# A change to a kernel

A Trainium2 kernel in raw Bass. Each change is traced through the code before it is run; then its result is given, and at the end why.

## The inputs

From the reference program:

~~~python
kernel_name = 'mk_adaln_d1_jaxref_r2_1c199f'
~~~

The reference program's inputs, by name, type and shape:

~~~text
L0_attn_x: float32 [1, 8192, 512]
L0_attn_Wq: float32 [1024, 512]
L0_attn_Wk: float32 [1024, 512]
L0_attn_Wv: float32 [1024, 512]
L0_attn_Wo: float32 [512, 1024]
L0_attn_Wg: float32 [1024, 512]
L0_attn_Wog: float32 [1024, 512]
L0_attn_Wd: float32 [16, 512]
L0_attn_bd: float32 [16]
L0_attn_norm_w: float32 [1024]
L0_ffn_W_r: float32 [512, 512]
L0_ffn_W_k: float32 [512, 512]
L0_ffn_W_v: float32 [512, 512]
L0_ffn_mu_r: float32 [512]
L0_ffn_mu_k: float32 [512]
L0_c: float32 [1, 512]
L0_wmod: float32 [512, 3072]
~~~

## The kernel

This version passes the check below. Parts that the changes do not touch are left out, as marked.

~~~python
from contextlib import ExitStack
import concourse.bass as bass
from concourse import mybir
F32 = mybir.dt.float32
F32R = mybir.dt.float32r
ALU = mybir.AluOpType
ACT = mybir.ActivationFunctionType
P = 128
DM = 512
HID = 1024
H = 16
DH = HID // H
TOK = 8192
CH = 128
NC = 2
T = NC * CH
NT = TOK // T
KD = DM // P
NP = HID // P
LN_EPS = 1e-5
RMS_EPS = 1.1920928955078125e-07
SA, CA, GA, SB, CB, GB = range(6)
def hold(eng, sem, value):
    if isinstance(value, int) and value <= 0:
        return
    eng.wait_ge(sem, value)
def signals(nc, ctx, prefix, names):
    return {n: ctx.enter_context(nc.semaphore(f"{prefix}_{n}")) for n in names.split()}
def three_passes(nc, out, w_hi, w_lo, x_hi, x_lo, first, last):
    nc.tensor.matmul(out, w_hi, x_hi, start=first, stop=False)
    nc.tensor.matmul(out, w_hi, x_lo, start=False, stop=False)
    return nc.tensor.matmul(out, w_lo, x_hi, start=False, stop=last)
def norm_parts(nc, ctx, name, sets):
    n = {"s": signals(nc, ctx, name, "x stats mv var_eps rstd xn")}
    for part, shape in (("x", [P, NC, DM]), ("stats", [P, sets, NC, 6]), ("mv", [P, sets, NC, 2]),
                        ("var_eps", [P, sets, NC]), ("rstd", [P, sets, NC])):
        n[part] = ctx.enter_context(nc.sbuf_tensor(f"{name}_norm_{part}", shape, F32))
    return n
def prepare(nc, t, jobs, name, norm=None, x_first=None, first=None):
    NS, NB = 4, 4
    is_mod = [len(job) == 2 for job in jobs]
    scales = [not m and job[1] is not None for m, job in zip(is_mod, jobs)]
    before = lambda flags, n: sum(flags[:n])
    banks_before = lambda n: 4 * (n - before(is_mod, n))
    with ExitStack() as ctx:
        stage = [ctx.enter_context(nc.sbuf_tensor(f"{name}_stage{n}", [P, 4, 512], F32)) for n in range(NS)]
        scaled = ctx.enter_context(nc.sbuf_tensor(f"{name}_scaled", [P, 4, 512], F32))
        sign = ctx.enter_context(nc.sbuf_tensor(f"{name}_sign", [P, 4, KD], F32))
        sums = ctx.enter_context(nc.sbuf_tensor(f"{name}_sums", [P, 2, 512], F32))
        bank = [ctx.enter_context(nc.psum_tensor(f"{name}_ps{n}", [P, 512], F32)) for n in range(NB)]
        mod_ps = [ctx.enter_context(nc.psum_tensor(f"{name}_mod{n}", [P, 512], F32)) for n in range(2)]
        s = signals(nc, ctx, name, "turned hi lo scaled read sum mod_out gate step "
                    "small filled masks exp one silu wd wd_hi mu")
        loaded = [ctx.enter_context(nc.semaphore(f"{name}_loaded{n}")) for n in range(NS)]
        if first:
            NV = 2 * KD + NP
            wd_rows = ctx.enter_context(nc.sbuf_tensor("wd_rows", [H, DM], F32))
            vec_rows = ctx.enter_context(nc.sbuf_tensor("vec_rows", [NV, P], F32))
            c_col = ctx.enter_context(nc.sbuf_tensor("c_col", [P, KD], F32))
            silu = ctx.enter_context(nc.sbuf_tensor("silu", [P, 3, KD], F32))
            wd_ps = ctx.enter_context(nc.psum_tensor("wd_ps", [P, 512], F32))
        block = ctx.enter_context(nc.Block())
        @block.sync
        def _(sp):
            for n, job in enumerate(jobs):
                if n >= NS:
                    m = n - NS
                    if scales[m]:
                        sp.wait_ge(s["scaled"], before(scales, m + 1))
                    else:
                        sp.wait_ge(s["read"], m + 1)
                sp.dma_start(stage[n % NS][:, :, :], job[0]).then_inc(loaded[n % NS], 16)
# ... lines 73 to 82 left out
        def _(pe):
            if first:
                pe.wait_ge(s["masks"], 1)
            for n, job in enumerate(jobs):
# ... lines 87 to 95 left out
                if scales[n]:
                    pe.wait_ge(s["scaled"], before(scales, n + 1))
                else:
                    pe.wait_ge(loaded[n % NS], 16 * (n // NS + 1))
                src = scaled if scales[n] else stage[n % NS]
                for k in range(4):
                    m = banks_before(n) + k
# ... lines 103 to 116 left out
        def bank_ready(eng, n, k):
            if k < 3:
                eng.wait_ge(s["turned"], 3 * (n - before(is_mod, n)) + k + 1)
            else:
                eng.wait_ge(s["read"], n + 1)
        @block.gpsimd
        def _(pool):
# ... lines 124 to 136 left out
            for n, job in enumerate(jobs):
                if scales[n]:
# ... lines 139 to 144 left out
                    for r in range(4):
                        last = nc.gpsimd.tensor_scalar(scaled[:, r, :], stage[n % NS][:, r, :], job[1][:, r:r + 1],
                                                       1.0, ALU.mult, ALU.mult)
                    last.then_inc(s["scaled"], 1)
        @block.scalar
        def _(act):
# ... lines 151 to 154 left out
            for n, job in enumerate(jobs):
                if is_mod[n]:
                    continue
                for k, (hi, _, col_scale) in enumerate(job[2]):
                    m = banks_before(n) + k
                    bank_ready(act, n, k)
                    if col_scale is None:
                        nc.scalar.copy(hi, bank[m % NB][:, :]).then_inc(s["hi"], 1)
                    else:
                        nc.scalar.activation(hi, bank[m % NB][:, :], ACT.Copy, scale=col_scale).then_inc(s["hi"], 1)
        @block.vector
        def _(dve):
            if first:
# ... lines 168 to 175 left out
                dve.wait_ge(s["one"], 2)
                nc.vector.tensor_tensor(t["silu_c"][:, :], c_col[:, :], silu[:, 2, :], ALU.mult).then_inc(s["silu"], 1)
            def finish_mod(n):
                v, m = jobs[n][1], before(is_mod, n)
# ... lines 180 to 184 left out
                if v in (CA, CB):
                    nc.vector.tensor_scalar(t["ca1" if v == CA else "cb1"][:, :], g, 1.0, None, ALU.add)
                if v in (GA, GB):
                    nc.vector.tensor_scalar(sign[:, 0, :], g, 0.0, 2.0, ALU.is_ge, ALU.mult)
                    nc.vector.scalar_tensor_tensor(out=sign[:, 1, :], in0=g, scalar=-1.0, in1=g, op0=ALU.mult,
                                                   op1=ALU.max).then_inc(s["step"], 1)
                    dve.wait_ge(s["step"], 2 * gates + 1)
                    nc.vector.tensor_scalar(sign[:, 2, :], sign[:, 1, :], 0.25, None, ALU.max)
                    nc.vector.tensor_scalar(sign[:, 3, :], sign[:, 0, :], -1.0, None, ALU.add).then_inc(s["step"], 1)
                    dve.wait_ge(s["step"], 2 * gates + 2)
                    nc.vector.tensor_tensor(t["ga" if v == GA else "gb"][:, :], sign[:, 2, :], sign[:, 3, :],
                                            ALU.mult).then_inc(s["gate"], 1)
                    dve.wait_ge(s["gate"], gates + 1)
            unfinished = None
            for n, job in enumerate(jobs):
# ... lines 200 to 211 left out
                if n == 4 and norm:
                    dve.wait_ge(norm["s"]["rstd"], 1)
                    for c in range(NC):
                        nc.vector.tensor_scalar(norm["x"][:, c, :], norm["x"][:, c, :], norm["mv"][:, 0, c, 0:1],
                                                norm["rstd"][:, 0, c:c + 1], ALU.subtract,
                                                ALU.mult).then_inc(norm["s"]["xn"], 1)
                if is_mod[n]:
                    m = before(is_mod, n)
                    dve.wait_ge(loaded[n % NS], 16 * (n // NS + 1))
                    for k in range(KD):
                        rows, weight = stage[n % NS][:, k, :], t["silu_c"][:, k:k + 1]
                        if k == 0:
                            if first:
                                dve.wait_ge(s["silu"], 1)
                            nc.vector.tensor_scalar(sums[:, m % 2, :], rows, weight, None, ALU.mult).then_inc(s["sum"], 1)
                        else:
                            dve.wait_ge(s["sum"], KD * m + k)
                            nc.vector.scalar_tensor_tensor(out=sums[:, m % 2, :], in0=rows, scalar=weight, in1=sums[:, m % 2, :],
                                                           op0=ALU.mult, op1=ALU.add).then_inc(s["sum"], 1)
                    if unfinished is not None:
                        finish_mod(unfinished)
                    unfinished = n
                    continue
                if unfinished is not None:
                    finish_mod(unfinished)
                    unfinished = None
                for k, (hi, lo, col_scale) in enumerate(job[2]):
                    m = banks_before(n) + k
                    dve.wait_ge(s["hi"], m + 1)
                    if col_scale is None:
                        nc.vector.tensor_tensor(lo, bank[m % NB][:, :], hi.bitcast(F32),
                                                ALU.subtract).then_inc(s["lo"], 1)
                    else:
                        nc.vector.scalar_tensor_tensor(out=lo, in0=bank[m % NB][:, :], scalar=col_scale,
                                                       in1=hi.bitcast(F32), op0=ALU.mult,
                                                       op1=ALU.subtract).then_inc(s["lo"], 1)
                if n == 1 and first:
# ... lines 249 to 257 left out
                    dve.wait_ge(s["mu"], 1)
                    nc.vector.tensor_scalar(t["one_minus_mu"][:, :, :], t["mu"][:, :, :], -1.0, 1.0, ALU.mult, ALU.add)
KINDS = "gqk"
VZ = (512 + H) // 2
USES = [(kind, b) for b in range(4) for kind in KINDS] + [("v", b) for b in range(4)]
USES += [(kind, b) for b in range(4, NP) for kind in KINDS] + [("v", 4), ("v", 5)]
BY_ACT = [u for u in USES if u[0] != "k"]
NU, NA = len(USES), len(BY_ACT)
def attention_pass(nc, t, W, norm, x_v, o_v, h_v, cum_v, cum_b):
    with ExitStack() as ctx:
        def sb(name, shape, dt=F32):
            return ctx.enter_context(nc.sbuf_tensor(name, shape, dt))
        def ps(name, shape):
            return ctx.enter_context(nc.psum_tensor(name, shape, F32))
# ... lines 272 to 278 left out
        o = sb("o", [P, 2, NC, CH])
        prob = sb("prob", [P, 2, 4, CH])
        g_raw = sb("g_raw", [P, NC * H])
        sb("q_filler", [P, 16])
# ... lines 283 to 295 left out
        psB = ps("psB", [P, 2, 4, CH])
        psS, psX, psN = psB[:, :, 0:2, :], psB[:, 0, 2:4, :], psB[0:2 * NC * H, 1, 2, :]
        psQ = ps("psQ", [P, 4, CH])
        psI, psK = psQ[:, 0:2, :], psQ[:, 2:4, :]
# ... lines 300 to 303 left out
        s = signals(nc, ctx, "a", "xT hT h_hi h_lo h_kept zb softin e1 l soft g_raw cum w_new n_turned n_out n_rows "
                 "cur proj by_act k e mask score prob kT kw inc mid state held ready gla inter o zero")
        s.update(norm["s"])
        store = [ctx.enter_context(nc.semaphore(f"a_store{n}")) for n in range(2)]
        spread = [ctx.enter_context(nc.semaphore(f"a_spread{n}")) for n in range(4)]
        grow = [ctx.enter_context(nc.semaphore(f"a_grow{n}")) for n in range(2)]
        block = ctx.enter_context(nc.Block())
        def evacuated(eng, i, u):
            if u < 0:
                i, u = i - 1, u + NU
                if isinstance(i, int) and i < 0:
                    return
            kind, b = USES[u]
            if kind == "k":
                hold(eng, s["k"], NP * i + b + 1)
            else:
                hold(eng, s["by_act"], NA * i + BY_ACT.index(USES[u]) + 1)
        def proj_done(i, use):
            return NU * i + USES.index(use) + 1
        def act_done(i, use):
            return NA * i + BY_ACT.index(use) + 1
        def spread_rows(sp, i, p):
            hold(sp, s["e"], NP * i + p - 3)
            sp.dma_start(cum_rows[:, p % 4, :, :].rearrange("p (c h) t -> p c h t", c=NC),
                         cum_b[i, 0, :, 2 * p:2 * p + 2, :].unsqueeze(0).to_broadcast([P, NC, 2, CH])
                         ).then_inc(spread[p % 4], 16)
        def grow_rows(sp, i, p):
            hold(sp, s["inter"], NP * i + p - 1)
            for h in range(2):
                sp.dma_start(grown[h * DH:(h + 1) * DH, p % 2, :, :],
                             cum_b[i, 1, :, 2 * p + h, :].unsqueeze(0).to_broadcast([DH, NC, CH])
                             ).then_inc(grow[p % 2], 16)
# ... lines 336 to 357 left out
                if p == 0 and proj:
                    sp.wait_ge(s["h_lo"], KD * (i + 1))
                    for part, h in enumerate((h_hi, h_lo)):
                        sp.dma_start(h_v[i, :, part, :, :], h[:, :, :].bitcast(F32)).then_inc(s["h_kept"], 16)
        @block.sync
        def _(sp):
            sp_tile(sp, 0, False, True, True)
            sp_tile(sp, 1, True, True, True)
            with sp.Fori(2, NT - 1) as i:
                sp_tile(sp, i, True, True, True)
            sp_tile(sp, NT - 1, True, True, False)
            sp_tile(sp, NT, True, False, False)
            for n in range(2):
                sp.wait_ge(store[n], 16 * NP // 2 * NT)
            sp.wait_ge(s["h_kept"], 32 * NT)
        def project(i, kind, b, pe):
            u = USES.index((kind, b))
            bank = psJ[u % 2]
            evacuated(pe, i, u - 2)
            for k in range(KD):
                if u == 0:
                    pe.wait_ge(s["h_lo"], KD * i + k + 1)
                if kind == "v":
                    c, at, n = (b // 2, b % 2 * VZ, VZ) if b < 4 else (b - 4, 0, 512)
                    hh, hl = (a[:, k, c * CH:(c + 1) * CH] for a in (h_hi, h_lo))
                    wh, wl = (a[:, k, at:at + n] for a in W["v0" if b < 4 else "v1"])
                    last = three_passes(nc, bank[:, 0:n], hh, hl, wh, wl, k == 0, k == KD - 1)
                else:
                    wh, wl = (a[:, k, b * P:(b + 1) * P] for a in W[kind])
                    last = three_passes(nc, bank[:, 0:T], wh, wl, h_hi[:, k, :], h_lo[:, k, :], k == 0, k == KD - 1)
            last.then_inc(s["proj"], 1)
        def turn_x(pe, n):
            pe.wait_ge(s["xn"], NC * (n + 1))
            hold(pe, s["hT"], KD * n)
            hold(pe, s["w_new"], n)
            for k in range(KD):
                for c in range(NC):
                    last = nc.tensor.transpose(psT[:, k, c * CH:(c + 1) * CH], x[:, c, k * P:(k + 1) * P],
                                               t["ident"][:, :])
                last.then_inc(s["xT"], 1)
        def weigh_v(pe, n, p):
            pe.wait_ge(s["prob"], n + 1)
            hold(pe, s["o"], n)
            for c in range(NC):
                for h in range(2):
                    last = nc.tensor.matmul(psO[h * DH:(h + 1) * DH, c, :],
                                            v[:, c, p * P + h * DH:p * P + (h + 1) * DH],
                                            prob[:, p % 2, 2 * h + c, :], start=True, stop=True,
                                            tile_position=(0, h * DH))
            last.then_inc(s["gla"], 1)
        def pe_tile(pe, i, gla, proj, prep, opens=False):
            j = i - 1
            for p in range(NP):
                n = NP * j + p
                if gla:
                    pe.wait_ge(s["k"], n + 1)
                    hold(pe, s["prob"], n)
                    if p == 7 and proj:
                        pe.wait_ge(s["n_out"], i + 1)
                    for c in range(NC):
                        last = nc.tensor.transpose(psX[:, c, :], kg[:, p, c * CH:(c + 1) * CH], t["ident"][:, :])
                    last.then_inc(s["kT"], 1)
                if p == 6 and proj:
                    pe.wait_ge(s["g_raw"], i + 1)
                    for n3, m in enumerate(("upto", "after", "ones")):
                        last = nc.tensor.matmul(psC[:, n3 * NC * H:(n3 + 1) * NC * H], t[m][:, :], g_raw[:, :],
                                                start=True, stop=True)
                    last.then_inc(s["cum"], 1)
                if p == 0 and gla:
                    project(j, "v", 4, pe)
                if p > 0 and proj:
                    project(i, "g", p - 1, pe)
                if gla:
                    if p > 0 or not opens:
                        weigh_v(pe, n - 1, (p - 1) % NP)
                    pe.wait_ge(s["kw"], n + 1)
                    hold(pe, s["inter"], n)
                    pe.wait_ge(s["by_act"], act_done(j, ("q", p)))
                    pe.wait_ge(s["by_act"], act_done(j, ("v", 5 if p > 3 else 3)))
                    for c in range(NC):
                        for h in range(2):
                            r = slice(h * DH, (h + 1) * DH)
                            last = nc.tensor.matmul(psK[r, c, r], kw[:, c, r],
                                                    v[:, c, p * P + h * DH:p * P + (h + 1) * DH],
                                                    start=True, stop=True, tile_position=(0, h * DH))
                    last.then_inc(s["inc"], 1)
                    for c in range(NC):
                        for b in range(2):
                            for h in range(2):
                                r, rows = slice(h * DH, (h + 1) * DH), slice(b * DH, (b + 1) * DH)
                                last = nc.tensor.matmul(psS[rows, h, c, :], kg[r, p, c * CH + b * DH:c * CH + (b + 1) * DH],
                                                        q[r, p, c * CH:(c + 1) * CH], start=True, stop=True,
                                                        tile_position=(h * DH, b * DH))
                    last.then_inc(s["score"], 1)
                    nc.tensor.matmul(psI[:, 0, :], state[:, p, :], q[:, p, 0:CH], start=True,
                                     stop=True).then_inc(s["held"], 1)
                if p == 0 and gla:
                    project(j, "v", 5, pe)
                if p > 0 and proj:
                    project(i, "q", p - 1, pe)
                    if p == 6:
                        pe.wait_ge(s["w_new"], i + 1)
                    project(i, "k", p - 1, pe)
                if gla:
                    pe.wait_ge(s["state"], n + 1)
                    nc.tensor.matmul(psI[:, 1, :], mid[:, :], q[:, p, CH:T], start=True,
                                     stop=True).then_inc(s["ready"], 1)
                if p == 4 and proj:
                    for b in range(4):
                        project(i, "v", b, pe)
                if p == 6 and proj:
                    nc.tensor.transpose(psN, w_new[:, 0:2, :].rearrange("p a b -> p (a b)"),
                                        t["ident"][:, :]).then_inc(s["n_turned"], 1)
                if p == 6 and prep:
                    turn_x(pe, i + 1)
            if proj:
                for kind in KINDS:
                    project(i, kind, NP - 1, pe)
        @block.tensor
        def _(pe):
            turn_x(pe, 0)
            pe_tile(pe, 0, False, True, True)
            pe_tile(pe, 1, True, True, True, True)
            with pe.Fori(2, NT - 1) as i:
                pe_tile(pe, i, True, True, True)
            pe_tile(pe, NT - 1, True, True, False)
            pe_tile(pe, NT, True, False, False)
            weigh_v(pe, NP * NT - 1, NP - 1)
        def affine_h(act, n):
            hold(act, s["h_lo"], KD * n)
            for k in range(KD):
                act.wait_ge(s["xT"], KD * n + 2 * (k // 2) + 2)
                nc.scalar.activation(hT[:, k, :], psT[:, k, :], ACT.Identity, bias=t["mod"][:, SA, k:k + 1],
                                     scale=t["ca1"][:, k:k + 1]).then_inc(s["hT"], 1)
        def round_h(act, i):
            act.wait_ge(s["hT"], KD * (i + 1))
            hold(act, s["proj"], NU * i)
            hold(act, s["h_kept"], 32 * i)
            for k in range(KD):
                nc.scalar.copy(h_hi[:, k, :], hT[:, k, :]).then_inc(s["h_hi"], 1)
        def copy_v(act, i, b):
            bank = psJ[USES.index(("v", b)) % 2]
            act.wait_ge(s["proj"], proj_done(i, ("v", b)))
            hold(act, s["gla"], NP * (i - 1) + (4 if b < 4 else 8))
            if b >= 4:
                last = nc.scalar.copy(v[:, b - 4, 512:HID], bank[:, :])
            elif b % 2 == 0:
                last = nc.scalar.copy(v[:, b // 2, 0:VZ], bank[:, 0:VZ])
            else:
                nc.scalar.copy(v[:, b // 2, VZ:512], bank[:, 0:512 - VZ])
                last = nc.scalar.copy(zt[:, 0, b // 2, :], bank[:, 512 - VZ:VZ])
            last.then_inc(s["by_act"], 1)
        def copy_g(act, i, b):
            act.wait_ge(s["proj"], proj_done(i, ("g", b)))
            hold(act, s["k"], NP * i + b - 1)
            nc.scalar.activation(gate[:, b % 2, :], psJ[USES.index(("g", b)) % 2][:, 0:T], ACT.Tanh,
                                 scale=0.5).then_inc(s["by_act"], 1)
        def softplus(act, i):
            act.wait_ge(s["softin"], i + 1)
            nc.scalar.activation(zt[:, 0, :, :], zt[:, 2, :, :], ACT.Exp).then_inc(s["e1"], 1)
            act.wait_ge(s["e1"], i + 1)
            nc.scalar.activation(zt[:, 2, :, :], zt[:, 0, :, :], ACT.Ln, bias=1.0).then_inc(s["l"], 1)
        def copy_q(act, i, b):
            act.wait_ge(s["proj"], proj_done(i, ("q", b)))
            hold(act, s["ready"], NP * (i - 1) + b + 1)
            nc.scalar.copy(q[:, b, :], psJ[USES.index(("q", b)) % 2][:, 0:T]).then_inc(s["by_act"], 1)
        def turn_decay(act, i):
            act.wait_ge(s["cum"], i + 1)
            hold(act, s["cur"], i)
            nc.scalar.activation(w_new[:, 0, :], psC[:, 0:NC * H], ACT.Copy, scale=-1.0)
            nc.scalar.activation(w_new[:, 1:4, :], psC.rearrange("p (a b) -> p a b", a=3),
                                 ACT.Exp).then_inc(s["w_new"], 1)
        def act_tile(act, i, gla, proj, prep):
            j = i - 1
            for p in range(NP):
                n = NP * j + p
                if gla:
                    act.wait_ge(s["mask"], n + 1)
                    hold(act, s["gla"], n - 1)
                    if p == 0:
                        act.wait_ge(s["cur"], i)
                    for c in range(NC):
                        for h in range(2):
                            last = nc.scalar.activation(prob[:, p % 2, 2 * h + c, :], cum_rows[:, p % 4, 2 * c + h, :], ACT.Exp,
                                                        bias=w_cur[:, 0, c, 2 * p + h:2 * p + h + 1], scale=-1.0)
                    last.then_inc(s["e"], 1)
                    if p == 6 and proj:
                        turn_decay(act, i)
                    if p == 1:
                        copy_v(act, j, 5)
                if p == 0 and gla:
                    copy_v(act, j, 4)
                if p == 0 and proj:
                    round_h(act, i)
                if p > 0 and proj:
                    copy_g(act, i, p - 1)
                    if p == 5:
                        softplus(act, i)
                    copy_q(act, i, p - 1)
                if p == 4 and proj:
                    for b in range(4):
                        copy_v(act, i, b)
                if p == 6 and proj and not gla:
                    turn_decay(act, i)
                if p == 7 and prep:
                    affine_h(act, i + 1)
            if proj:
                copy_g(act, i, NP - 1)
                copy_q(act, i, NP - 1)
        @block.scalar
        def _(act):
            affine_h(act, 0)
            act_tile(act, 0, False, True, True)
            act_tile(act, 1, True, True, True)
            with act.Fori(2, NT - 1) as i:
                act_tile(act, i, True, True, True)
            act_tile(act, NT - 1, True, True, False)
            act_tile(act, NT, True, False, False)
        def norm_stats(dve, n):
            dve.wait_ge(s["x"], 16 * (n + 1))
            for c in range(NC):
                last = nc.vector.bn_stats(stats[:, c, :], x[:, c, :])
            last.then_inc(s["stats"], 1)
            dve.wait_ge(s["stats"], n + 1)
            nc.vector.memset(tick[:, 0:1], 0.0)
            for c in range(NC):
                last = nc.vector.bn_aggr(mv[:, c, :], stats[:, c, :])
            last.then_inc(s["mv"], 1)
            dve.wait_ge(s["mv"], n + 1)
            nc.vector.tensor_scalar(var_eps[:, :], mv[:, :, 1], LN_EPS, None, ALU.add).then_inc(s["var_eps"], 1)
        def norm_x(dve, n):
            dve.wait_ge(s["rstd"], n + 1)
            for c in range(NC):
                nc.vector.tensor_scalar(x[:, c, :], x[:, c, :], mv[:, c, 0:1], rstd[:, c:c + 1], ALU.subtract,
                                        ALU.mult).then_inc(s["xn"], 1)
        def rest_h(dve, i, k):
            dve.wait_ge(s["h_hi"], KD * i + k + 1)
            nc.vector.tensor_tensor(h_lo[:, k, :], hT[:, k, :], h_hi[:, k, :].bitcast(F32),
                                    ALU.subtract).then_inc(s["h_lo"], 1)
        def gate_k(dve, i, b):
            dve.wait_ge(s["by_act"], act_done(i, ("g", b)))
            dve.wait_ge(s["proj"], proj_done(i, ("k", b)))
            hold(dve, s["ready"], NP * (i - 1) + b + 1)
            nc.vector.scalar_tensor_tensor(out=kg[:, b, :], in0=gate[:, b % 2, :], scalar=1.0,
                                           in1=psJ[USES.index(("k", b)) % 2][:, 0:T], op0=ALU.add,
                                           op1=ALU.mult).then_inc(s["k"], 1)
        def add_o(dve, n, p, j):
            dve.wait_ge(s["gla"], n + 1)
            dve.wait_ge(s["inter"], n + 1)
            hold(dve, store[p % 2], 16 * (NP // 2 * j + p // 2))
            nc.vector.tensor_tensor(o[:, p % 2, :, :], inter[:, :, :], psO[:, :, :], ALU.add).then_inc(s["o"], 1)
        def dve_tile(dve, i, gla, proj, prep, opens=False):
            j = i - 1
            for p in range(NP):
                n = NP * j + p
                if p == 5 and proj:
                    dve.wait_ge(s["by_act"], act_done(i, ("v", 3)))
                    nc.vector.tensor_tensor(zt[:, 1, :, :], zt[:, 0, :, :],
                                            t["bd"][:, :].unsqueeze(1).to_broadcast([P, NC, H]),
                                            ALU.add).then_inc(s["zb"], 1)
                    dve.wait_ge(s["zb"], i + 1)
                    nc.vector.scalar_tensor_tensor(out=zt[:, 2, :, :], in0=zt[:, 1, :, :], scalar=-1.0,
                                                   in1=zt[:, 1, :, :], op0=ALU.mult, op1=ALU.min).then_inc(s["softin"], 1)
                if gla:
                    if p == 0:
                        dve.wait_ge(s["cur"], i)
                    dve.wait_ge(s["kT"], n + 1)
                    hold(dve, s["inc"], n)
                    nc.vector.tensor_tensor(
                        kw[:, :, :].rearrange("p c (h d) -> p c h d", h=2),
                        psX.rearrange("p c (h d) -> p c h d", h=2),
                        w_cur[:, 2, :, 2 * p:2 * p + 2].unsqueeze(3).to_broadcast([P, NC, 2, DH]),
                        ALU.mult).then_inc(s["kw"], 1)
                    dve.wait_ge(s["e"], n + 1)
                    dve.wait_ge(s["score"], n + 1)
                    nc.vector.tensor_tensor(prob[:, p % 2, :, :].rearrange("p (h c) t -> p h c t", h=2),
                                            prob[:, p % 2, :, :].rearrange("p (h c) t -> p h c t", h=2), psS, ALU.mult).then_inc(s["prob"], 1)
                    if p > 0 or not opens:
                        add_o(dve, n - 1, (p - 1) % NP, j if p else j - 1)
                    dve.wait_ge(s["held"], n + 1)
                    hold(dve, s["ready"], n)
                    for h in range(2):
                        r = slice(h * DH, (h + 1) * DH)
                        last = nc.vector.scalar_tensor_tensor(
                            out=mid[r, r], in0=state[r, p, r], scalar=w_cur[r, 3, 0, 2 * p + h:2 * p + h + 1],
                            in1=psK[r, 0, r], op0=ALU.mult, op1=ALU.add)
                    last.then_inc(s["mid"], 1)
                if gla:
                    dve.wait_ge(s["mid"], n + 1)
                    for h in range(2):
                        r = slice(h * DH, (h + 1) * DH)
                        last = nc.vector.scalar_tensor_tensor(
                            out=state[r, p, r], in0=mid[r, r], scalar=w_cur[r, 3, 1, 2 * p + h:2 * p + h + 1],
                            in1=psK[r, 1, r], op0=ALU.mult, op1=ALU.add)
                    last.then_inc(s["state"], 1)
                if p == 0 and proj:
                    for k in range(2 if gla else KD):
                        rest_h(dve, i, k)
                if p == 5 and proj:
                    dve.wait_ge(s["l"], i + 1)
                    nc.vector.scalar_tensor_tensor(out=zt[:, 0, :, :], in0=zt[:, 1, :, :], scalar=0.0, in1=zt[:, 2, :, :],
                                                   op0=ALU.max, op1=ALU.add).then_inc(s["soft"], 1)
                    dve.wait_ge(s["soft"], i + 1)
                    nc.vector.tensor_scalar(g_raw[:, :], zt[:, 0, :, :].rearrange("p c h -> p (c h)"), -1.0, None,
                                            ALU.mult).then_inc(s["g_raw"], 1)
                if p == 6 and proj:
                    dve.wait_ge(s["n_turned"], i + 1)
                    hold(dve, s["n_rows"], 16 * i)
                    nc.vector.tensor_copy(cum_out[:, :], psN).then_inc(s["n_out"], 1)
                if p == 4 and prep:
                    norm_stats(dve, i + 1)
                if p == 5 and prep:
                    norm_x(dve, i + 1)
                if p > 0 and proj:
                    gate_k(dve, i, p - 1)
                if gla:
                    dve.wait_ge(s["ready"], n + 1)
                    hold(dve, s["o"], n)
                    dve.wait_ge(grow[p % 2], 32 * (NP // 2 * j + p // 2 + 1))
                    nc.vector.tensor_tensor(inter[:, :, :], grown[:, p % 2, :, :], psI[:, 0:2, :],
                                            ALU.mult).then_inc(s["inter"], 1)
                    if p == 0 and proj:
                        rest_h(dve, i, 2)
                    if p == 0 and proj:
                        rest_h(dve, i, 3)
            if proj:
                dve.wait_ge(s["w_new"], i + 1)
                hold(dve, s["state"], NP * i)
                nc.vector.tensor_copy(w_cur[:, :, :, :].rearrange("p a c h -> p (a c h)"),
                                      w_new[:, :, :].rearrange("p a b -> p (a b)")).then_inc(s["cur"], 1)
                gate_k(dve, i, NP - 1)
        @block.vector
        def _(dve):
            nc.vector.memset(state[:, :, :], 0.0)
            nc.vector.memset(mid[:, :], 0.0).then_inc(s["zero"], 1)
            dve.wait_ge(s["zero"], 1)
            dve_tile(dve, 0, False, True, True)
            dve_tile(dve, 1, True, True, True, True)
            with dve.Fori(2, NT - 1) as i:
                dve_tile(dve, i, True, True, True)
            dve_tile(dve, NT - 1, True, True, False)
            dve_tile(dve, NT, True, False, False)
            add_o(dve, NP * NT - 1, NP - 1, NT - 1)
        def rsqrt(pool, n):
            pool.wait_ge(s["var_eps"], n + 1)
            nc.gpsimd.tensor_tensor(rstd[:, :], var_eps[:, :], t["minus_half"][:, 0:NC], ALU.pow).then_inc(s["rstd"], 1)
        def mask_rows(pool, i, p, fill):
            pool.wait_ge(spread[p % 4], 16 * (NP // 4 * i + p // 4 + 1))
            hold(pool, s["mask"], NP * i + p)
            nc.gpsimd.tensor_tensor(tick[:, 1:2], t["zeros"][:, :], t["zeros"][:, :], ALU.mult)
            nc.gpsimd.affine_select(out=cum_rows[:, p % 4, :, :], in_=cum_rows[:, p % 4, :, :], compare_op=ALU.is_ge,
                                    fill=fill, base=0, pattern=[[0, 4], [1, CH]],
                                    channel_multiplier=-1).then_inc(s["mask"], 1)
        def pool_tile(pool, i, gla, proj, prep, fill):
            j = i - 1
            for p in range(NP):
                if gla:
                    mask_rows(pool, j, p, fill)
                if p == 4 and prep:
                    rsqrt(pool, i + 1)
        @block.gpsimd
        def _(pool):
            far = pool.to_reg(1.0e30)
            pool_tile(pool, 0, False, True, True, far)
            pool_tile(pool, 1, True, True, True, far)
            with pool.Fori(2, NT - 1) as i:
                pool_tile(pool, i, True, True, True, far)
            pool_tile(pool, NT - 1, True, True, False, far)
            pool_tile(pool, NT, True, False, False, far)
def output_pass(nc, t, W, x_v, o_v, h_v, out_v):
    with ExitStack() as ctx:
        def sb(name, shape, dt=F32):
            return ctx.enter_context(nc.sbuf_tensor(name, shape, dt))
        def ps(name, shape):
            return ctx.enter_context(nc.psum_tensor(name, shape, F32))
        sb("h_filler", [P, 48])
        h_hi = sb("h_hi2", [P, KD, T], F32R)
        h_lo = sb("h_lo2", [P, KD, T], F32R)
        sb("o_filler", [P, 80])
        o = sb("o_cols", [P, NP, T])
        og = sb("og", [P, 2, 2, T])
        sq = sb("sq", [P, NP, T])
        z_hi = sb("z_hi", [P, NP, T], F32R)
        z_lo = sb("z_lo", [P, NP, T], F32R)
        x1 = sb("x1", [P, NC, DM])
        x1_old = sb("x1_old", [P, NC, DM])
        x2n = sb("x2n", [P, NC, DM])
        ra_hi = sb("ra_hi", [P, KD, T], F32R)
        ra_lo = sb("ra_lo", [P, KD, T], F32R)
        sb("x_filler", [P, 80])
        xk_hi = sb("xk_hi", [P, KD, T], F32R)
        xk_lo = sb("xk_lo", [P, KD, T], F32R)
        h2 = sb("h2", [P, KD, T + 1])
        sb("b_filler", [P, 8])
        mix = sb("mix", [P, KD, T])
        prev = sb("prev", [P, KD, T])
        r = sb("r_gate", [P, NC, DM])
        relu = sb("relu", [P, 2, 2, T])
        stats = sb("stats", [P, NC, 6])
        mv = sb("mv", [P, NC, 2])
        var_eps = sb("var_eps", [P, 2, NC])
# ... lines 759 to 769 left out
        def load_h(sp, i):
            for part, h in enumerate((h_hi, h_lo)):
                sp.dma_start(h[:, :, :].bitcast(F32), h_v[i, :, part, :, :]).then_inc(s["hl"], 16)
# ... lines 773 to 788 left out
        def _(sp):
            load_h(sp, 0)
            sp.dma_start(o[:, :, :], o_v[0]).then_inc(s["ol"], 16)
            sp_tile(sp, 0, True, False, True)
            sp_tile(sp, 1, True, True, True)
            with sp.Fori(2, NT - 1) as i:
                sp_tile(sp, i, True, True, True)
            sp_tile(sp, NT - 1, True, True, False)
            sp_tile(sp, NT, False, True, False)
            sp.wait_ge(s["store"], 16 * NC * NT)
        def turn(pe, src, sem):
            for k in range(KD):
                for c in range(NC):
                    last = nc.tensor.transpose(psT[:, k, c * CH:(c + 1) * CH], src[:, c, k * P:(k + 1) * P],
                                               t["ident"][:, :])
                last.then_inc(sem, 1)
        def rows_product(bank, a_hi, a_lo, w, c, half, blocks, ready=()):
            for k in range(blocks):
                for at, eng, sem, value in ready:
                    if at == k:
                        eng.wait_ge(sem, value)
                ah, al = (a[:, k, c * CH:(c + 1) * CH] for a in (a_hi, a_lo))
                wh, wl = (a[:, k, half * 512:(half + 1) * 512] for a in w)
                last = three_passes(nc, bank[:, :], ah, al, wh, wl, k == 0, k == blocks - 1)
            return last
        def turn_x2(pe, j):
            pe.wait_ge(s["xn2"], NC * (j + 1))
            hold(pe, s["h2"], KD * j)
            turn(pe, x2n, s["xT2"])
        def pe_tile(pe, i, att, ffn, prep, behind=False):
            j = i - 1
            if ffn and not behind:
                turn_x2(pe, j)
            if att:
                pe.wait_ge(s["hl"], 32 * (i + 1))
                for n in range(4):
                    if n < 2:
                        hold(pe, s["relu"], KD * (i - 1))
                    else:
                        pe.wait_ge(s["sg"], 4 * i + n - 1)
                    for b in range(2 * n, 2 * n + 2):
# ... lines 830 to 836 left out
            if att:
# ... lines 838 to 844 left out
                for c in range(NC):
                    ready = [(2 * n, pe, s["zl"], 4 * i + n + 1) for n in range(4)]
                    rows_product(psW[c], z_hi, z_lo, W["o"], c, 0, NP, ready if c == 0 else ()).then_inc(s["wo"], 1)
            if ffn:
                pe.wait_ge(s["xr"], j + 1)
# ... lines 850 to 854 left out
            if ffn:
                pe.wait_ge(s["xk"], j + 1)
                pe.wait_ge(s["x1"], NC * (i + 1) if att else NC * i)
                hold(pe, s["relu"], KD * j)
                for n in range(KD):
# ... lines 860 to 865 left out
                for c in range(NC):
                    ready = [(k, pe, s["ka"], KD * j + k + 1) for k in range(KD)]
                    rows_product(psR[c], ra_hi, ra_lo, W["v2"], c, 0, KD, ready if c == 0 else ()).then_inc(s["kv"], 1)
        @block.tensor
        def _(pe):
            pe_tile(pe, 0, True, False, True)
            pe_tile(pe, 1, True, True, True, True)
            with pe.Fori(2, NT - 1) as i:
                pe_tile(pe, i, True, True, True)
            pe_tile(pe, NT - 1, True, True, False)
            pe_tile(pe, NT, False, True, False)
        def act_tile(act, i, att, ffn, prep):
            j = i - 1
            def copy_z(n):
                act.wait_ge(s["z"], 4 * i + n + 1)
                nc.scalar.copy(z_hi[:, 2 * n:2 * n + 2, :], o[:, 2 * n:2 * n + 2, :]).then_inc(s["zh"], 1)
# ... lines 882 to 908 left out
            if ffn:
                for n in range(KD):
                    act.wait_ge(s["kt"], KD * j + n + 1)
                    hold(act, s["ka"], KD * j + n - 1 if n else KD * j)
                    nc.scalar.activation(relu[:, n % 2, 0, :], psK[n][:, 0:T], ACT.Relu).then_inc(s["relu"], 1)
                    act.wait_ge(s["relu"], KD * j + n + 1)
                    nc.scalar.activation(relu[:, n % 2, 1, :], relu[:, n % 2, 0, :], ACT.Square).then_inc(s["k2"], 1)
        @block.scalar
        def _(act):
            act.wait_ge(s["zero"], 1)
            act_tile(act, 0, True, False, True)
            act_tile(act, 1, True, True, True)
            with act.Fori(2, NT - 1) as i:
                act_tile(act, i, True, True, True)
            act_tile(act, NT - 1, True, True, False)
            act_tile(act, NT, False, True, False)
        def row_stats(dve, n):
            for c in range(NC):
                last = nc.vector.bn_stats(stats[:, c, :], x1[:, c, :])
            last.then_inc(s["st2"], 1)
            dve.wait_ge(s["st2"], n + 1)
            nc.vector.memset(tick[:, 0:1], 0.0)
            for c in range(NC):
                last = nc.vector.bn_aggr(mv[:, c, :], stats[:, c, :])
            last.then_inc(s["mv2"], 1)
            dve.wait_ge(s["mv2"], n + 1)
            nc.vector.tensor_scalar(var_eps[:, 0, :], mv[:, :, 1], LN_EPS, None, ALU.add).then_inc(s["ve2"], 1)
        def norm_second(dve, n):
            dve.wait_ge(s["rstd2"], n + 1)
            hold(dve, s["xT2"], KD * n)
            for c in range(NC):
                nc.vector.tensor_scalar(x2n[:, c, :], x1[:, c, :], mv[:, c, 0:1], rstd[:, 0, c:c + 1],
                                        ALU.subtract, ALU.mult).then_inc(s["xn2"], 1)
        def shift_mix(dve, j, m, hi, lo, s_prev, s_mix, s_hi, s_lo):
            for k in range(KD):
                last = nc.vector.tensor_scalar(prev[:, k, :], h2[:, k, 0:T], t["one_minus_mu"][:, m, k:k + 1], None,
                                               ALU.mult)
            last.then_inc(s_prev, 1)
            dve.wait_ge(s_prev, j + 1)
            for k in range(KD):
                last = nc.vector.scalar_tensor_tensor(out=mix[:, k, :], in0=h2[:, k, 1:T + 1],
                                                      scalar=t["mu"][:, m, k:k + 1], in1=prev[:, k, :],
                                                      op0=ALU.mult, op1=ALU.add)
            last.then_inc(s_mix, 1)
            dve.wait_ge(s_mix, j + 1)
# ... lines 954 to 956 left out
        def rest_z(dve, i, n):
            dve.wait_ge(s["zh"], 4 * i + n + 1)
            nc.vector.tensor_tensor(z_lo[:, 2 * n:2 * n + 2, :], o[:, 2 * n:2 * n + 2, :],
                                    z_hi[:, 2 * n:2 * n + 2, :].bitcast(F32), ALU.subtract).then_inc(s["zl"], 1)
        def dve_tile(dve, i, att, ffn, prep):
            j = i - 1
            if att:
                dve.wait_ge(s["sq"], 2 * (i + 1))
                for n in range(4):
                    cols = o[:, 2 * n:2 * n + 2, :]
                    dve.wait_ge(s["sg"], 4 * i + n + 1)
                    nc.vector.tensor_tensor(cols, cols, og[:, n % 2, :, :], ALU.mult).then_inc(s["z"], 1)
                    if n > 0:
                        rest_z(dve, i, n - 1)
                rest_z(dve, i, 3)
                dve.wait_ge(s["ss"], i + 1)
                nc.vector.tensor_scalar(var_eps[:, 1, :], psR[0][:, 0:NC], 1.0 / HID, RMS_EPS, ALU.mult,
                                        ALU.add).then_inc(s["ve3"], 1)
            if ffn:
# ... lines 976 to 983 left out
            if att:
                dve.wait_ge(s["rstd3"], i + 1)
                dve.wait_ge(s["xb"], 16 * (i + 1))
                for c in range(NC):
                    dve.wait_ge(s["wo"], NC * i + c + 1)
                    nc.vector.scalar_tensor_tensor(out=x1[:, c, :], in0=psW[c][:, :], scalar=rstd[:, 1, c:c + 1],
                                                   in1=x1[:, c, :], op0=ALU.mult, op1=ALU.add).then_inc(s["x1"], 1)
                dve.wait_ge(s["x1"], NC * (i + 1))
                row_stats(dve, i)
# ... lines 993 to 1002 left out
            if ffn:
                for c in range(NC):
                    dve.wait_ge(s["kv"], NC * j + c + 1)
                    nc.vector.tensor_tensor(r[:, c, :], psR[c][:, :], r[:, c, :], ALU.mult).then_inc(s["fin1"], 1)
                    dve.wait_ge(s["fin1"], NC * j + c + 1)
                    nc.vector.tensor_tensor(r[:, c, :], x1_old[:, c, :], r[:, c, :], ALU.add).then_inc(s["fin"], 1)
# ... lines 1009 to 1012 left out
        def _(dve):
            nc.vector.memset(h2[:, :, 0:1], 0.0).then_inc(s["zero"], 1)
            dve.wait_ge(s["zero"], 1)
            nc.vector.memset(tick[:, 0:1], 0.0).then_inc(s["last"], 1)
            dve_tile(dve, 0, True, False, True)
            dve_tile(dve, 1, True, True, True)
            with dve.Fori(2, NT - 1) as i:
                dve_tile(dve, i, True, True, True)
            dve_tile(dve, NT - 1, True, True, False)
            dve_tile(dve, NT, False, True, False)
        def rsqrt(pool, which, n, ready, done):
            pool.wait_ge(ready, n + 1)
            nc.gpsimd.tensor_tensor(rstd[:, which, :], var_eps[:, which, :], t["minus_half"][:, 0:NC],
                                    ALU.pow).then_inc(done, 1)
        def pool_tile(pool, i, att, ffn, prep):
            if att:
                pool.wait_ge(s["sq"], 2 * (i + 1))
                nc.gpsimd.tensor_tensor(sq[:, 0:4, :], sq[:, 0:4, :], sq[:, 4:8, :], ALU.add).then_inc(s["sum4"], 1)
                pool.wait_ge(s["sum4"], i + 1)
                nc.gpsimd.tensor_tensor(sq[:, 0:2, :], sq[:, 0:2, :], sq[:, 2:4, :], ALU.add).then_inc(s["sum2"], 1)
                pool.wait_ge(s["sum2"], i + 1)
                nc.gpsimd.tensor_tensor(sq[:, 0, :], sq[:, 0, :], sq[:, 1, :], ALU.add).then_inc(s["sum1"], 1)
                rsqrt(pool, 1, i, s["ve3"], s["rstd3"])
                rsqrt(pool, 0, i, s["ve2"], s["rstd2"])
        @block.gpsimd
        def _(pool):
            pool_tile(pool, 0, True, False, True)
            pool_tile(pool, 1, True, True, True)
            with pool.Fori(2, NT - 1) as i:
                pool_tile(pool, i, True, True, True)
            pool_tile(pool, NT - 1, True, True, False)
def adaln_gla_block(nc, x, wq, wk, wv, wo, wg, wog, wd, bd, norm_w, w_r, w_k, w_v, mu_r, mu_k, c, wmod, out):
    o_dram = nc.dram_tensor("o_dram", (NT, P, NP, T), F32).ap()
    x_v = x.rearrange("a (i c p) d -> (a i) p c d", c=NC, p=CH)
    out_v = out.rearrange("a (i c p) d -> (a i) p c d", c=NC, p=CH)
    cum_dram = nc.dram_tensor("cum_dram", (NT, 2 * NC * H, CH), F32).ap()
    cum_v = cum_dram
    cum_b = cum_dram.rearrange("i (a c h) t -> i a c h t", a=2, c=NC)
    h_dram = nc.dram_tensor("h_dram", (NT, P, 2, KD * T), F32).ap()
    h_v = h_dram.rearrange("i p a (k t) -> i p a k t", k=KD)
    o_v = o_dram.rearrange("i p b (c t) -> i p b c t", c=NC)
    with ExitStack() as ctx:
# ... lines 1055 to 1062 left out
        ):
            t[name] = ctx.enter_context(nc.sbuf_tensor(f"c_{name}", shape, dt))
        small = {"c": c, "wd": wd, "bd": bd, "mu_r": mu_r, "mu_k": mu_k, "norm_w": norm_w}
        wmod_v = wmod.rearrange("(p t) (v n) -> v p t n", t=KD, v=6)
        def pair(ctx2, name, blocks, width):
            return [ctx2.enter_context(nc.sbuf_tensor(f"w_{name}_{part}", [P, blocks, width], F32R))
                    for part in ("hi", "lo")]
        def rows(w, n):
            return w.rearrange("(n r p) d -> n p r d", r=4, p=P)[n]
        with ExitStack() as first:
            W = {name: pair(first, name, KD, HID) for name in "qgk"}
            W["v0"] = pair(first, "v0", KD, 512 + H)
            norm = norm_parts(nc, first, "an", 1)
            first.enter_context(nc.sbuf_tensor("a_filler", [P, 8], F32))
# ... lines 1077 to 1079 left out
            for name, w in (("q", wq), ("g", wg), ("k", wk), ("v", wv)):
                for n in range(2):
                    half = t["half"][:, 0:1] if name == "k" else None
                    into, at = (W[f"v{n}"], 0) if name == "v" else (W[name], n * 512)
                    cols = [(*(a[:, k, at:at + 512] for a in into), half) for k in range(KD)]
                    jobs.append((rows(w, n), None, cols))
# ... lines 1086 to 1089 left out
        with ExitStack() as second:
            W = {"og": pair(second, "og", KD, HID), "o": pair(second, "o", NP, DM)}
# ... lines 1092 to 1106 left out
_INS = ["L0_attn_x", "L0_attn_Wq", "L0_attn_Wk", "L0_attn_Wv", "L0_attn_Wo", "L0_attn_Wg", "L0_attn_Wog", "L0_attn_Wd",
        "L0_attn_bd", "L0_attn_norm_w", "L0_ffn_W_r", "L0_ffn_W_k", "L0_ffn_W_v", "L0_ffn_mu_r", "L0_ffn_mu_k", "L0_c",
        "L0_wmod"]
def kernel(**inputs):
# ... lines 1111 to 1116 left out
    for name in _INS:
        a = _np.ascontiguousarray(inputs[name])
        arrays[f"in_{name}_dram"] = a
        args.append(nc.dram_tensor(f"in_{name}_dram", a.shape, _mybir.dt.from_np(a.dtype), kind="ExternalInput").ap())
    out = nc.dram_tensor("out_0_dram", (1, TOK, DM), _mybir.dt.float32, kind="ExternalOutput").ap()
# ... lines 1122 to 1125 left out
~~~

## The check

Each version is built for the chip and then run in the instruction-level simulator with its race detector on. The run must end, and the outputs must be finite and agree with the reference within bounds. A version can fail by a data race, a semaphore race, a deadlock, NaN or inf, wrong values, a read of memory that it has not written, or a refusal by the build. The simulator fills memory that was never written with NaN and refuses most reads of bytes that still belong to an earlier tile. The race detector takes semaphore waits and drains, with what follows from them, as order. Queue order serves between TensorE's matmuls and transposes, except in the row-tile case below; on another engine it does not order a compute instruction's write after an earlier compute instruction's read, whatever the distance. It also counts as data races, when nothing orders them, two engines on one PSUM bank and 32-partition quadrant, reads included; two matmuls from different row tiles of one tiling mode into one bank and quadrant; and two Pool instructions in which different Q7 cores both read or both write the same 16 partitions, the cores being counted from each operand's start partition. A wait on an engine's compute instruction covers its earlier compute instructions. Most reads of SBUF or PSUM bytes last written under another tensor's name are refused, padding included.

## Change 1, to the kernel above

~~~diff
--- before.py
+++ after.py
@@ -628,12 +628,6 @@
                         psX.rearrange("p c (h d) -> p c h d", h=2),
                         w_cur[:, 2, :, 2 * p:2 * p + 2].unsqueeze(3).to_broadcast([P, NC, 2, DH]),
                         ALU.mult).then_inc(s["kw"], 1)
-                    dve.wait_ge(s["e"], n + 1)
-                    dve.wait_ge(s["score"], n + 1)
-                    nc.vector.tensor_tensor(prob[:, p % 2, :, :].rearrange("p (h c) t -> p h c t", h=2),
-                                            prob[:, p % 2, :, :].rearrange("p (h c) t -> p h c t", h=2), psS, ALU.mult).then_inc(s["prob"], 1)
-                    if p > 0 or not opens:
-                        add_o(dve, n - 1, (p - 1) % NP, j if p else j - 1)
                     dve.wait_ge(s["held"], n + 1)
                     hold(dve, s["ready"], n)
                     for h in range(2):
@@ -650,6 +644,13 @@
                             out=state[r, p, r], in0=mid[r, r], scalar=w_cur[r, 3, 1, 2 * p + h:2 * p + h + 1],
                             in1=psK[r, 1, r], op0=ALU.mult, op1=ALU.add)
                     last.then_inc(s["state"], 1)
+                    dve.wait_ge(s["e"], n + 1)
+                    dve.wait_ge(s["score"], n + 1)
+                    dve.wait_ge(s["score"], n + 1)
+                    nc.vector.tensor_tensor(prob[:, p % 2, :, :].rearrange("p (h c) t -> p h c t", h=2),
+                                            prob[:, p % 2, :, :].rearrange("p (h c) t -> p h c t", h=2), psS, ALU.mult).then_inc(s["prob"], 1)
+                    if p > 0 or not opens:
+                        add_o(dve, n - 1, (p - 1) % NP, j if p else j - 1)
                 if p == 0 and proj:
                     for k in range(2 if gla else KD):
                         rest_h(dve, i, k)
~~~

### Trace

1. Hunk one removes from `dve_tile`, between the `kw` product and `mid`: the waits `e >= n + 1` and `score >= n + 1`, the in-place product of `prob[:, p % 2]` with `psS` (increments `prob`), and the guarded `add_o` (reads `inter` and `psO`, writes `o`, increments `o`). Hunk two puts the same lines after the `state` increment, with the `score` wait doubled. No shape, tag or index changes.

2. Banks involved. `psB` is [P, 2, 4, 128] F32, 4096 bytes per partition, so two banks. `psS = psB[:, :, 0:2, :]` covers columns 0-255 of both banks. `psX = psB[:, 0, 2:4, :]` lies in the first. `psN = psB[0:2 * NC * H, 1, 2, :]` is partitions 0-63, columns 256-383 of the second. `psQ` is one bank holding `psI` and `psK`.

3. Can the new order deadlock? First gla trip, i=1, p=0, n=0: PE waits `k >= 1` and turns kg; `opens` skips `weigh_v`. It waits `kw >= 1`, then issues inc, score and held. DVE needs `held >= 1` for `mid`, which PE reaches without the new `prob`. `state` becomes 1, and PE can issue ready. DVE then waits `e >= 1`, which ACT gives after `mask >= 1` and `cur >= 1`, and does `prob`.

4. A middle trip, n=5: `weigh_v(4)` needs `prob >= 5`, from DVE trip 4, and `o >= 4`, from `add_o(3)` in trip 4. Between held and `state >= 6` PE runs projections q4 and k4. Bank reuse there needs k3, from `gate_k` in trip 4, and g4, from ACT after e of trip 5, whose hold is `gla >= 4`. None needs `prob` 6. DVE's `add_o(4)` needs `gla >= 5`, issued before inc. The last trip, n = 8·32-1 = 255, has the same pattern, with the tail `add_o` after `weigh_v(255)`. No cycle appears; the doubled wait is met whenever its twin is.

5. Is `inter` overwritten while `add_o` reads it? The next write stands behind `hold(dve, s["o"], n)`, and `add_o(n - 1)` raises `o` to n. That closes it. `w_cur` is rewritten at the tile's end; ACT's bias read is covered because DVE passed `e >= n + 1` earlier on its own queue, and `hold(dve, s["state"], NP * i)` covers the `mid` and `state` reads, and the older `kw` reads.

6. Is `psX` rewritten during the later `psS` read? PE at trip n+1 runs `hold(pe, s["prob"], n)` with its own n, thus `prob` count covering the previous product. Ordered. The score matmuls follow that too. `prob` slots: ACT refills after `gla >= n - 1`, after `weigh_v(n - 2)` read the slot. Closed.

7. What did `state` order that it no longer does? Previously `state >= n + 1` implied that product n and `add_o(n - 1)` were complete. PE's work after that wait is ready in `psI`, v projections at p=4, and at p=6 `nc.tensor.transpose(psN, ...)` and `turn_x`. The ready matmul is in `psQ`, which the moved product does not touch.

8. The `psN` transpose, first with gla at i=1, p=6, j=0, n=6. PE passes `state >= 7`, issues ready, then the transpose with no further wait. Its earlier waits in this trip are `k >= 7`, `prob >= 6` (product 5), `g_raw >= 2`, `o >= 5`, `w_new >= 2`, `kw >= 7`, `inter >= 6`, `by_act` for q6 and v5, and projection evacuations. `w_new` comes from ACT after `cum`, and ACT has no wait on `prob` product 6. `k` counts reached are from `gate_k` in earlier DVE trips.

9. DVE at the same trip raises `state` to 7, then waits `e >= 7` and `score >= 7` and reads all of `psS`, including the second bank on partitions 0-63. Both `score` and `e` precede it without depending on the transpose. DVE's `n_turned >= 2` wait comes after the product, so it orders the `psN` copy only. Thus a TensorE write and a VectorE read of one bank and quadrants 0 and 1 have no order in either direction. The columns are disjoint, but the Trainium skill's PSUM page says that a different address in the same bank and quadrant still collides.

10. Could `add_o` race similarly? `weigh_v` holds `o`, so `psO` rewrites are ordered. `psC`'s definition is left out; its write at p=6 is behind `g_raw >= i + 1`, raised in DVE trip 5 after that trip's `add_o`, so a shared bank would be ordered there. `psT`'s place is also left out and is not guessed at.

11. Weighing: no deadlock, overwritten value or illegal operand was found. The missing order at p=6 exists for every tile with both gla and proj, starting with tile 1, whatever the timing. The forecast is a PSUM bank race between the `prob` product's read of `psS` and the `psN` transpose.

Verdict before the run: it fails with a data race (chance of passing: 4 in 100).

### Result

The version failed with a data race.

~~~text
PsumBankConflict: PSUM bank conflict (core 0): PE WRITE(psB) and the earlier DVE READ(psB) both use PSUM bank 1, partitions 0-31, and nothing orders them: the earlier instruction is DVE instruction #164 and engine PE is only synchronized with DVE instructions through #163.
Prior Instruction I-4504 : DVE TensorTensor wait:S[a_score]>=7 out=[dt.float32@prob_set:[[1024, 128], [1, 512]]] in=[dt.float32@prob_set:[[1024, 128], [1, 512]], dt.float32@psB_set:[[1024, 128], [512, 2], [1, 256]]] op=AluOpType.mult  update:S[a_prob]++1
Current Instruction I-1817 :  PE Matmult out=[dt.float32@psB_set+768:[[1024, 64], [1, 128]]] in=[dt.float32@c_ident_set:[[128, 128], [1, 128]], dt.float32@w_new_set:[[128, 128], [1, 64]]] start_tensor_calc=True stop_tensor_calc=True is_transpose=True tile_size=(128, 64) tile_position=(0, 0)  update:S[a_n_turned]++1
~~~

## Trying a fix

Step 9 found this fault: PE's Matmult is the `psN` transpose at `psB_set+768`, and DVE instruction #164 is the `prob` product reading `psS` in bank 1. PE is synchronized only through #163, so it must wait for `prob` at n + 1 before the transpose.

~~~diff
--- before.py
+++ after.py
@@ -467,4 +467,5 @@
                         project(i, "v", b, pe)
                 if p == 6 and proj:
+                    hold(pe, s["prob"], n + 1)
                     nc.tensor.transpose(psN, w_new[:, 0:2, :].rearrange("p a b -> p (a b)"),
                                         t["ident"][:, :]).then_inc(s["n_turned"], 1)
~~~

At i=1, p=6 the wait asks for `prob` 7, exactly the product that reads `psS`. In tile 0 the value is -1, so `hold` skips it. The product needs `e`, `score` and `state`, all reachable before the transpose, so no cycle appears. The return path stays ordered by `n_out` at p=7. The remaining risk is a second conflict that rests on the left-out placement of `psT` or `psC`. Chance of passing: 91 in 100.

The patched version passed the check.

The run confirms that the added order is enough for the check in every tile; the patched version was not run on a chip. The patch cures the fault: `hold` asks for exactly the product that reads `psS`. It keeps the whole move and gives up only the overlap of that product with the `psN` transpose and `turn_x` behind it, since trip 7 opens with a wait for the same `prob` count.

## Why change 1 failed

The rule is the PSUM one: a TensorE write and a VectorE read of one bank and quadrant need an order, even at disjoint columns. Before the change the product stood ahead of the `state` increment, so PE's wait for `state` covered it. The Trainium skill's PSUM page says that such an overlap raises `PSUM_COLLISION` and mostly gives the reader wrong data, so a run on a chip would meet that error whenever the two overlap (not run).

The trace in hindsight. The forecast was right. Steps 8 and 9 decided it: no wait between the `state` wait and the `psN` transpose covers product 6, and the product's own waits do not depend on the transpose.

Step 4 is false in "Bank reuse there needs k3": `USES` puts v0 to v3 between k3 and g4, so q4 has index 17 and its bank was last used by index 15, v3, which ACT copies in trip 4. The finding of no cycle stands, and the patched version keeps the moved order.

Step 7's list of PE's work after the `state` wait is incomplete: after trip 7 the loop `for kind in KINDS: project(i, kind, NP - 1, pe)` also runs behind it. Those projections write `psJ`, not `psB`, so the forecast is unchanged.

Step 10 left `psC` and `psT` open for want of printed lines. The patched version shows no conflict there under the check.

To carry over. When PSUM work moves behind a semaphore increment on its engine, list what each other engine reads or writes in PSUM after waiting on that semaphore, and compare by bank and quadrant, including slices under other names such as `psN` beside `psS`.
